# A change to a kernel

A Trainium2 kernel in raw Bass. Each change is traced through the code before it is run; then its result is given, and at the end why.

## The inputs

From the reference program:

~~~python
kernel_name = 'mk_adaln_ffn_d4_seqx_r4_2518c5'
~~~

The reference program's inputs, by name, type and shape:

~~~text
x: float32 [4, 512, 512]
fside_BxSxS_0: float32 [4, 512, 512]
cond_512: float32 [4, 128]
L0_cond_w: float32 [512]
L0_cond_u: float32 [512]
L0_ffn_w1: float32 [2048, 512]
L0_ffn_b1: float32 [2048]
L0_ffn_ln_g: float32 [2048]
L0_ffn_ln_b: float32 [2048]
L0_ffn_w2: float32 [512, 2048]
L0_ffn_b2: float32 [512]
L1_cond_w: float32 [512]
L1_cond_u: float32 [512]
L1_ffn_w_up: float32 [1024, 512]
L1_ffn_w_down: float32 [512, 1024]
L2_cond_w: float32 [512]
L2_cond_u: float32 [512]
L2_ffn_W_gate: float32 [8, 512]
L2_ffn_w_gate_proj: float32 [8, 512, 256]
L2_ffn_w_up_proj: float32 [8, 512, 256]
L2_ffn_w_down_proj: float32 [8, 256, 512]
L3_cond_w: float32 [512]
L3_cond_u: float32 [512]
L3_ffn_SU_ug: float32 [512]
L3_ffn_SU_dp: float32 [2048]
L3_ffn_Wscale_ug: float32 [4096]
L3_ffn_Wscale_dp: float32 [512]
L3_ffn_W_up: float32 [2048, 512]
L3_ffn_W_gate: float32 [2048, 512]
L3_ffn_W_down: float32 [512, 2048]
~~~

## The kernel

This version passes the check below. Parts that the changes do not touch are left out, as marked.

~~~python
from contextlib import ExitStack
import concourse.bass as bass
from concourse import mybir
F32 = mybir.dt.float32
F32R = mybir.dt.float32r
BF16 = mybir.dt.bfloat16
F16 = mybir.dt.float16
U32 = mybir.dt.uint32
ALU = mybir.AluOpType
ACT = mybir.ActivationFunctionType
AXIS = mybir.AxisListType
ds = bass.ds
P = 128
LAYERS = 4
BATCH, TIME, CH = 4, 512, 512
TOK = BATCH * TIME
CT = CH // P
# ... lines 18 to 23 stand in the diff
NCHUNK = 8
HT = CHUNK // P
GU = CT * CHUNK
DN = HT * CH
WCOLS = 2 * GU + DN
# ... lines 29 to 32 left out
ROUTE_CONSTANTS = (("before", P), ("number", P), ("index", EXPERTS), ("lane", 1), ("token", TILES), ("of_expert", EXPERTS), ("block_of_expert", 1))
ROUTE_COLS = sum(width for _, width in ROUTE_CONSTANTS)
# ... lines 35 to 46 left out
    def at(self, i):
        return self.sem, self.start + (i + 1) * self.step
# ... lines 49 to 51 left out
class Core:
# ... lines 53 to 69 left out
    def sb(self, scope, name, shape, dtype):
        return scope.enter_context(self.nc.sbuf_tensor(name, shape, dtype))
    def pair(self, scope, name, shape, dtype):
        return [self.sb(scope, f"{name}{s}", shape, dtype) for s in range(2)]
    def banks(self, scope, name, shape, dtype=F32):
        return scope.enter_context(self.nc.psum_tensor(name, shape, dtype))
# ... lines 76 to 79 left out
class Tables:
    def __init__(self, core, scope, c, d, bank):
        self.c, self.d, self.bank, self.events = c, d, bank, core.event
        sb = lambda n, k: core.sb(scope, n, [P, k], F32)
# ... lines 84 to 86 left out
        self.loaded, self.constants, self.tf_sum = core.event("tab_loaded", 16), core.event("tab_constants"), core.event("tab_cond_sum")
# ... lines 88 to 93 left out
    def cond_sum(self, eng):
        eng.wait_ge(*self.loaded.at(4))
        eng.wait_ge(*self.constants.at(0))
        eng.matmul(self.bank[:, 0:BATCH], self.c["ones"][:, :], self.cond[:, :], start=True, stop=True).then_inc(*self.tf_sum.inc)
    def functions(self, eng):
        eng.wait_ge(*self.constants.at(0))
# ... lines 100 to 105 left out
    def set_constants(self, eng):
# ... lines 107 to 114 left out
        eng.memset(c["ones"][:, :], 1.0).then_inc(*self.constants.inc)
# ... lines 116 to 118 left out
        eng.tensor_copy(c["H128"][:, :], self.h128[:, :])
# ... lines 120 to 144 left out
class WholeTransform:
# ... lines 146 to 154 left out
    def product(self, eng, i, p):
        eng.wait_ge(*self.loaded[p].at(i // 2))
        if i >= 1:
            eng.wait_ge(*self.out_done.at(i - 1))
        eng.matmul(self.bank[:, :], self.h[:, :], self.a[p][:, :], start=True, stop=True).then_inc(*self.multiplied.inc)
    def evacuate(self, eng, i, p):
# ... lines 161 to 163 left out
        eng.activation(self.out[p][:, :], self.bank[:, :], ACT.Copy).then_inc(*self.out_done.inc)
# ... lines 165 to 187 left out
class Wkv:
    def __init__(self, core, scope, c, d, out, layer, slots, gate=None, preloads=(), banks=(),
                 first=0, count=UNITS, tiles=None, added=()):
        self.preloads, self.layer, self.c, self.banks = preloads, layer, c, banks
        self.core, self.slots, self.gate, self.count = core, slots, gate, count
# ... lines 193 to 206 left out
    def E(self, name):
        return self.e.setdefault(name, self.core.event(self.tag + name))
# ... lines 209 to 321 left out
    def den_on_tensor(self, eng, i, p):
# ... lines 323 to 326 left out
        if i >= 1:
            eng.wait_ge(*self.E("num_out" if len(self.banks) == 1 and "num" not in self.added else "den_out").at(i - 1))
        parts = (self.eu, self.fd) if "both" in self.added else (self.eu, self.fd, self.bd)
        for t, part in enumerate(parts):
# ... lines 331 to 340 left out
        for t, part in enumerate((self.k, self.fn, self.bn)):
# ... lines 342 to 383 left out
    def take_den(self, eng, i, p):
        fd = self.fd[p][:, :]
        eng.wait_ge(*self.done("den", i))
        eng.activation(fd, self.banks[0][:, :] if self.banks else fd, ACT.Relu, bias=self.c["minus_tiny"][:, :]).then_inc(*self.E("den_out").inc)
# ... lines 388 to 393 left out
        eng.activation(r0, fd, ACT.Ln, bias=self.c["tiny"][:, :]).then_inc(*self.E("ln").inc)
    def take_num(self, eng, i, p):
        eng.wait_ge(*self.E("num").at(i))
        eng.activation(self.fn[p][:, :], self.banks[-1][:, :], ACT.Copy).then_inc(*self.E("num_out").inc)
# ... lines 398 to 400 left out
        eng.activation(r0, r0, ACT.Exp, scale=-1.0).then_inc(*self.E("recip").inc)
# ... lines 402 to 404 left out
    def newton(self, eng, i, p):
# ... lines 406 to 409 left out
        eng.scalar_tensor_tensor(fd, fd, 2.0, r0, ALU.subtract, ALU.mult).then_inc(*self.E("newton").inc)
    def quotient(self, eng, i, p):
        fn, fd = self.fn[p][:, :], self.fd[p][:, :]
        eng.wait_ge(*self.E("newton").at(i))
        eng.wait_ge(*(self.E("num_out").at(i) if self.banks and "num" not in self.added else self.done("num", i)))
        eng.scalar_tensor_tensor(fn, fn, self.neg_gain[:, ds(i, 1)], fd, ALU.mult, ALU.mult).then_inc(*self.E("ratio").inc)
    def gated(self, eng, i, p):
        fn = self.fn[p][:, :]
        eng.wait_ge(*self.E("ratio").at(i))
        eng.tensor_tensor(fn, self.gate[:, ds(i * TIME, TIME)], fn, ALU.mult).then_inc(*self.E("gated").inc)
    def store(self, eng, i, p):
        eng.wait_ge(*self.E("ratio" if self.gate is None else "gated").at(i))
# ... lines 422 to 427 left out
def front(core, c, d, z_out, down_mid):
# ... lines 429 to 431 left out
    E = lambda n: e.setdefault(n, core.event(f"front_{n}"))
# ... lines 433 to 436 left out
    with ExitStack() as s:
        gate = core.sb(s, "gate", [P, CT * TOK], F32)
# ... lines 439 to 460 left out
        def _(eng):
# ... lines 462 to 488 left out
        def _(eng):
# ... lines 490 to 509 left out
        def _(eng):
            def gates(slabs):
                for k in slabs:
                    eng.wait_ge(*x_in.at(k))
                    eng.activation(gate[:, k * TOK:(k + 1) * TOK], c["x"][:, k, :], ACT.Sigmoid).then_inc(*gate_done.inc)
                eng.preload_act_table_set(EXP_LN_TABLES)
# ... lines 516 to 540 left out
        def _(eng):
# ... lines 542 to 585 left out
def layer0(core, c, d, z_in, wkv_out, tern):
    nc = core.nc
    e = {}
    def E(name):
        return e.setdefault(name, core.event(f"l0_{name}"))
# ... lines 591 to 599 left out
    with ExitStack() as s:
        pair = lambda n, w, dt=F32: core.pair(s, f"l0_{n}_", [P, w], dt)
# ... lines 602 to 607 left out
        diag = [core.sb(s, "l0_diag", [P, P], F32)] * 2
# ... lines 609 to 617 left out
        w = Wkv(core, s, c, d, wkv_out, 1, 2, preloads=("recip",),
                banks=[core.banks(s, f"l0_wkv{k}", [P, TIME]) for k in range(2)])
# ... lines 620 to 624 left out
        def _(eng):
# ... lines 626 to 655 left out
        def _(eng):
# ... lines 657 to 680 left out
            def up(i, p):
# ... lines 682 to 688 left out
            def cols_of_q2(i, p):
                eng.wait_ge(*E("qm2").at(i))
                eng.wait_ge(*E("silu").at(up_to_last(i + 2)))
# ... lines 692 to 728 left out
        def _(eng):
# ... lines 730 to 736 left out
            def q1_cols(i, p):
                eng.wait_ge(*E("cols_of_q1").at(i))
                if i >= 2:
                    eng.wait_ge(*E("up").at(i - 2))
                eng.activation(qt1[p][:, :], p_t[:, :], ACT.Identity, bias=c["neg_of_half"][:, :]).then_inc(*E("qt1").inc)
            def diagonal(i, p):
                eng.wait_ge(*E("rdq1").at(i))
                if i >= 1:
                    eng.wait_ge(*E("up").at(i - 1))
                eng.activation(diag[p][:, :], c["ident"][:, :], ACT.Identity, scale=rdq1[p][:, :]).then_inc(*E("diag").inc)
            def silu(i, p):
                eng.wait_ge(*E("up").at(i))
                eng.wait_ge(*E("dq1").at(i))
                if i >= 2:
                    eng.wait_ge(*E("t").at(i - 2))
                    eng.wait_ge(*E("ss3").at(i - 2))
                eng.activation(a[p][:, :], p_a[:, :], ACT.Silu, scale=dq1[p][:, :]).then_inc(*E("silu").inc)
            def gelu(i, p):
                eng.wait_ge(*E("silu").at(i))
# ... lines 756 to 807 left out
        def _(eng):
# ... lines 809 to 838 left out
            def inverse1(i, p):
                eng.wait_ge(*E("iv1").at(i))
                if i >= 2:
                    eng.wait_ge(*E("diag").at(i - 2))
# ... lines 843 to 862 left out
        def _(eng):
# ... lines 864 to 917 left out
            eng.tensor_copy(ident16[:, :], c["ident"][:, :]).then_inc(*ident16_ready.inc)
# ... lines 919 to 959 left out
def layer1(core, c, d, ratio, wkv_out, down_mid, down_full, load_up):
    nc = core.nc
    e = {}
    def E(name):
        return e.setdefault(name, core.event(f"l1_{name}"))
    OT = FF1 // P
    r_in = core.dma_event("l1_ratio_loaded")
    with ExitStack() as s:
        pair = lambda n, w, dt=F32: core.pair(s, f"l1_{n}_", [P, w], dt)
        col = lambda n: core.pair(s, f"l1_{n}_", [P, 1], F32)
        rt, gate = pair("rt", CH), pair("gate", CH)
# ... lines 971 to 978 left out
        p_u = core.banks(s, "l1_pu", [P, FF1])
        p_g = core.banks(s, "l1_pg", [P, FF1])
# ... lines 981 to 992 left out
        w = Wkv(core, s, c, d, wkv_out, 2, 2, preloads=("recip",), added=("both", "later", "num"),
                banks=[core.banks(s, "l1_wkv", [P, TIME])])
        block = s.enter_context(nc.Block())
        @block.sync
        def _(eng):
# ... lines 998 to 1020 left out
        def _(eng):
# ... lines 1022 to 1036 left out
            def up(i, p):
# ... lines 1038 to 1046 left out
                last.then_inc(*E("up").inc)
# ... lines 1048 to 1103 left out
        def _(eng):
# ... lines 1105 to 1110 left out
            def q1_cols(i, p):
                eng.wait_ge(*E("cols_of_q1").at(i))
                if i >= 2:
                    eng.wait_ge(*E("up").at(i - 2))
                eng.activation(qt1[p][:, :], p_t[:, :], ACT.Identity, bias=c["neg_of_half"][:, :]).then_inc(*E("qt1").inc)
            def relu_h(i, p):
                eng.wait_ge(*E("up").at(i))
                if i >= 2:
                    eng.wait_ge(*E("difference").at(i - 2))
                eng.activation(h[p][:, :], p_u[:, :], ACT.Relu).then_inc(*E("relu").inc)
# ... lines 1121 to 1123 left out
            def split_h(i, p):
# ... lines 1125 to 1129 left out
                eng.activation(hh[p][:, :], sums[p][:, :], ACT.Copy).then_inc(*E("hh").inc)
# ... lines 1131 to 1141 left out
            def gate_row(i, p):
                if i >= 2:
                    eng.wait_ge(*E("rows_of_z").at(i - 2))
                eng.activation(t3(gate[p][:, :]), x_tile(i), ACT.Sigmoid).then_inc(*E("gate").inc)
            def q2_cols(i, p):
# ... lines 1147 to 1149 left out
                eng.activation(qt2[p][:, :], p_u[:, :], ACT.Identity, bias=c["neg_of_half"][:, :]).then_inc(*E("qt2").inc)
# ... lines 1151 to 1180 left out
        def _(eng):
# ... lines 1182 to 1189 left out
        def _(eng):
            def gated(i, p):
                eng.wait_ge(*r_in[p].at(i // 2))
                eng.wait_ge(*E("gate").at(i))
                eng.tensor_tensor(z[p][:, :], gate[p][:, :], rt[p][:, :], ALU.mult).then_inc(*E("z").inc)
# ... lines 1195 to 1201 left out
            def differences(i, p):
# ... lines 1203 to 1206 left out
                eng.tensor_tensor(sums[p][:, FF1 // 2:], first, second, ALU.subtract).then_inc(*E("difference").inc)
# ... lines 1208 to 1239 left out
            def low_h(i, p):
# ... lines 1241 to 1243 left out
                eng.tensor_tensor(hl[p][:, :], sums[p][:, :], hh[p][:, :].bitcast(F32), ALU.subtract).then_inc(*E("hl").inc)
            def max2(i, p):
# ... lines 1246 to 1248 left out
                eng.tensor_reduce(m2[p][:, :], p_g[:, :], AXIS.X, ALU.max, apply_absolute_value=True).then_inc(*E("m2").inc)
# ... lines 1250 to 1255 left out
            eng.tensor_copy(ident16[:, :], c["ident"][:, :]).then_inc(*ident16_ready.inc)
            hadamard_blocks(eng, H_built, H, c["H128"], 1)
            for j in range(TILES + 4):
# ... lines 1259 to 1276 left out
                for i in due(j, 0, TILES):
                    gated(i, i % 2)
# ... lines 1279 to 1296 left out
class LayerStart:
    def __init__(self, core, scope, d, up_front):
        self.d, self.flat = d, up_front[:, :, :].rearrange("p k n -> p (k n)")
        self.raw = self.flat[:, 0:WCOLS]
        rows = [self.flat[:, WCOLS + t * CH:WCOLS + (t + 1) * CH] for t in range(TPB + CT + HT)]
        self.parts, self.g, self.h = rows[0:TPB], rows[TPB:TPB + CT], rows[TPB + CT:]
# ... lines 1303 to 1310 stand in the diff
                          (self.su[:, :, :].rearrange("p b t -> p (b t)"), "su_dp"), (self.su_ug[:, :], "su_ug")):
            eng.dma_start(dst, self.d[name]).then_inc(*self.in_.inc)
    def load_weights(self, eng, i):
        eng.dma_start(self.raw[:, 0:2 * GU], self.d["gated"][ds(i * (P // BATCH), P), :]).then_inc(*self.w_in.inc)
        eng.dma_start(self.raw[:, 2 * GU:].rearrange("p (h n) -> p h n", h=HT),
                      self.d["down3"][ds(i * (CHUNK // BATCH), CHUNK), :]
                      .rearrange("(h p) n -> p h n", p=P)).then_inc(*self.w2_in[i // BATCH % 2].inc)
class LayerInput:
    def __init__(self, core, scope, c, d, ratio, banks, spare, start):
        self.core, self.c, self.d, self.ratio = core, c, d, ratio
        self.zhi = core.sb(scope, "zhi3", [P, CT, TOK], F32R)
        self.zlo = core.sb(scope, "zlo3", [P, CT, TOK], F32R)
        self.g = start.g
# ... lines 1324 to 1330 stand in the diff
        self.gathered = core.queue_event("in3_gathered", 2 * TPB)
    def E(self, name):
        return self.e.setdefault(name, self.core.event(f"in3_{name}"))
    def high(self, i):
        return self.zhi[:, :, i * TIME:(i + 1) * TIME]
    def low(self, i):
        return self.zlo[:, :, i * TIME:(i + 1) * TIME]
    def x(self, n):
        return self.c["x"][:, n % CT, n // CT * TIME:(n // CT + 1) * TIME]
    def load_ratio(self, eng, i):
# ... lines 1341 to 1343 left out
        eng.dma_start(self.high(i).bitcast(F32), ratio[:, :, i * TIME:(i + 1) * TIME]).then_inc(*self.ratio_in[i].inc)
# ... lines 1345 to 1351 left out
    def diagonals(self, eng, i):
        if i >= 1:
            eng.wait_ge(*self.E("cols_of_y").at(CT * (i - 1) + CT - 1))
# ... lines 1355 to 1361 stand in the diff
        for t in range(TPB):
            eng.wait_ge(*self.gathered[i % 2 * TPB + t].at(i // 2 * 2 + 1))
# ... lines 1364 to 1405 stand in the diff
    def z(self, eng, n):
        k, g = n % CT, self.g[n % CT][:, :]
        if k == 0:
            eng.wait_ge(*self.ratio_in[n // CT].at(0))
# ... lines 1410 to 1419 stand in the diff
        self.residual(eng, n + 1)
# ... lines 1421 to 1437 stand in the diff
    def E(name, step=1):
        return e.setdefault(name, core.event(f"moe_{name}", step))
    ZRS, GATES, ROWS, ZTS, ZCS, HS, OUTS = UNITS, 4, 7, 4, 3, 3, 3
    const_in = E("constants", 16)
# ... lines 1442 to 1445 left out
    DOWN_PIECES, DOWN_PIECE = 4, HT * EXPERTS * CH // 4
# ... lines 1447 to 1450 left out
    with ExitStack() as s:
        up_back = core.sb(s, "moe_up_back", [P, CT // 2, EXPERTS * WCOL], F32)
        up = [t[:, k, :] for t in (up_front, up_back) for k in range(CT // 2)]
        down_w = core.sb(s, "moe_down", [P, HT * EXPERTS * CH], F32)
        turn = core.sb(s, "rt_turn", [P, CT, P + EXPERTS], F32)
        consts = core.sb(s, "rt_consts", [P, ROUTE_COLS], F32)
        columns_of, at = {}, 0
        for name, width in ROUTE_CONSTANTS:
            columns_of[name], at = consts[:, at:at + width], at + width
        before, number, index, lane = (columns_of[n] for n in ("before", "number", "index", "lane"))
# ... lines 1461 to 1467 left out
        of_batch_sum, mask = core.sb(s, "rt_of_batch", [P, EXPERTS], F32), [small(f"mask{p}_", 8) for p in range(2)]
        apart = core.sb(s, "rt_apart", [P, TILES], F32)
        chosen, moved = (core.sb(s, f"rt_{n}", [P, 2, TILES, EXPERTS], F32) for n in ("chosen", "moved"))
        so_far = [core.sb(s, f"rt_so_far{b}", [P, EXPERTS], F32) for b in range(BATCH + 1)]
        weight, source = c["moe_weight"], c["moe_source"]
# ... lines 1473 to 1483 left out
        banks = [psum[:, k * 512:(k + 1) * 512] for k in range(8)]
        turned = psum[:, :].rearrange("p (t k n) -> p t k n", t=TPB, k=CT)
# ... lines 1486 to 1514 left out
        def _(eng):
            def load_ratio(n):
                eng.dma_start(zr[n][:, :], ratio[:, ds((n % CT * BATCH + n // CT) * TIME, TIME)]).then_inc(*ratio_in[n].inc)
            def load_up(k):
                eng.dma_start(up[CT // 2 + k], d["moe_up"][:, ds((CT // 2 + k) * EXPERTS * WCOL, EXPERTS * WCOL)]).then_inc(*back_in.inc)
# ... lines 1520 to 1548 left out
            eng.wait_ge(*E("x_plus_z").at(UNITS - 1))
            for j in range(TURNS + 2):
# ... lines 1551 to 1568 left out
                if j == TURNS:
                    eng.wait_ge(*E("gate_up").at(NB - 1))
# ... lines 1571 to 1576 left out
        def _(eng):
# ... lines 1578 to 1632 left out
            def gate_up(j):
                if j == 0:
                    eng.wait_ge(*up_in.at(UP_AHEAD - 1))
                    eng.wait_ge(*back_in.at(CT // 2 - 1))
                eng.wait_ge(*E("zc").at(j))
                if j >= 2:
                    eng.wait_ge(*E("silu").at(j - 2))
                    eng.wait_ge(*E("h").at(j - 2))
                for k in range(CT):
                    last = eng.matmul(p_gu[j % 2][:, :], zc[j % ZCS][:, k * P:(k + 1) * P], up[k][:, ds(columns[j], WCOL)],
                                      start=k == 0, stop=k == CT - 1)
                    if k == 1 and j + 1 < NB:
                        columns[j + 1] = column(j + 1)
                last.then_inc(*E("gate_up").inc)
# ... lines 1647 to 1722 left out
        def _(eng):
            def gate(n):
                if n >= GATES:
                    eng.wait_ge(*E("z").at(n - GATES))
                eng.activation(g[n % GATES][:, :], x_unit(n), ACT.Sigmoid).then_inc(*E("gate").inc)
            def weights():
                eng.wait_ge(*E("apart").at(0))
                for k, sign in ((0, 1.0), (1, -1.0)):
                    eng.activation(weight[:, :, k], apart[:, :], ACT.Sigmoid, scale=sign).then_inc(*E("weight").inc)
            def take_in_slot(b):
                eng.wait_ge(*E("in_slots").at(b))
                eng.activation(in_slot[:, b, :].rearrange("p (a n) -> p a n", a=2), p_slots[b], ACT.Copy).then_inc(*E("in_slot").inc)
            def rows(b):
# ... lines 1736 to 1738 left out
                for t in range(TPB):
# ... lines 1740 to 1744 left out
                    eng.activation(zrow[i % ROWS][:, :].rearrange("p (k n) -> p k n", k=CT), turned[:, t, :, 0:P], ACT.Copy).then_inc(*E("zrow").inc)
            def take_z(j):
                eng.wait_ge(*E("cols_of_z").at(j))
                if j >= ZCS:
                    eng.wait_ge(*E("gate_up").at(j - ZCS))
                eng.activation(zc[j % ZCS][:, :], p_zt[j % 2][:, :], ACT.Copy).then_inc(*E("zc").inc)
            def silu(j):
                eng.wait_ge(*E("gate_up").at(j))
                if j >= HS:
                    eng.wait_ge(*E("cols_of_h").at(j - HS))
                eng.activation(sg[j % HS][:, :], p_gu[j % 2][:, 0:EXP_H], ACT.Silu).then_inc(*E("silu").inc)
            def take_h(j):
# ... lines 1757 to 1759 left out
                eng.activation(hc[j % 2][:, :], p_ht[j % 2][:, 0:EXP_H], ACT.Copy).then_inc(*E("hc").inc)
            def out(j):
# ... lines 1762 to 1764 left out
                eng.activation(eo[j % OUTS][:, :], p_eo[j % 2][:, :], ACT.Copy).then_inc(*E("eo").inc)
# ... lines 1766 to 1833 left out
        def _(eng):
# ... lines 1835 to 1865 left out
        def _(eng):
            def z(n):
                eng.wait_ge(*ratio_in[n % ZRS].at(n // ZRS))
                eng.wait_ge(*E("gate").at(n))
# ... lines 1870 to 1914 left out
            def weights_apart():
                eng.tensor_tensor(apart[:, :], top[:, :, 0], top[:, :, 1], ALU.subtract).then_inc(*E("apart").inc)
            def tables():
                link = lambda ins: links(eng, ins, links.n)
                eng.wait_ge(*E("counts").at(0))
                eng.tensor_tensor(count[:, :], p_count[:, 0:EXPERTS], first_slot[:, :], ALU.subtract).then_inc(*E("counted").inc)
# ... lines 1921 to 1945 left out
            def hidden(j):
                eng.wait_ge(*E("silu").at(j))
                eng.tensor_tensor(sg[j % HS][:, :], p_gu[j % 2][:, EXP_H:], sg[j % HS][:, :], ALU.mult).then_inc(*E("h").inc)
# ... lines 1949 to 1952 left out
            eng.tensor_scalar(so_far[0][:, :], index, float(TOK // P), None, ALU.mult).then_inc(*E("so_far").inc)
            eng.tensor_scalar(first_slot[:, :], index, float(TOK), None, ALU.mult).then_inc(*E("first_slot").inc)
# ... lines 1955 to 1975 left out
            eng.wait_ge(*E("x_plus_z").at(UNITS - 1))
            w.set_ends(eng)
            for j in range(TURNS + 1):
# ... lines 1979 to 2010 left out
                for n in block_of(j, 0, 3):
                    hidden(n)
                for n in block_of(j, 0, 4):
                    hidden(n)
# ... lines 2015 to 2024 left out
    def over(eng, *what):
        for name in what:
# ... lines 2027 to 2031 left out
            elif name == "sources":
                eng.wait_ge(*E("sources").at(0))
                for k in range(2):
                    eng.wait_ge(*E("weight").at(k))
            elif name in ("ratio", "newton"):
                eng.wait_ge(*w.E(name).at(UNITS - 1))
# ... lines 2038 to 2040 left out
def gated_ffn(core, c, d, ratio, block, before, start):
    nc = core.nc
    e = {}
    def E(name, step=1):
        return e.setdefault(name, core.event(f"ffn3_{name}", step))
# ... lines 2046 to 2051 stand in the diff
        hf = start.h
        hh = [core.pair(s, f"ffn3_hh{t}_", [P, TIME], F32R) for t in range(HT)]
        hl = [core.pair(s, f"ffn3_hl{t}_", [P, TIME], F32R) for t in range(HT)]
        ws, su, out_s = start.ws, start.su, start.out_s
        gate_s = core.sb(s, "ffn3_gate_scale", [P, NCHUNK, BATCH], F32)
        up_s = core.sb(s, "ffn3_up_scale", [P, NCHUNK, BATCH], F32)
        gate_c = core.pair(s, "ffn3_gate_chunk", [P, HT], F32)
# ... lines 2059 to 2064 stand in the diff
            return parts[slot // BATCH][:, at:at + P]
        @block.sync
        def _(eng):
            def load(i, slot):
                if slot % BATCH:
                    return
                if i >= BATCH:
                    eng.wait_ge(*w_lo.at(i // BATCH - 1))
                start.load_weights(eng, i)
            def send_out(i, slot):
                if i >= N - BATCH:
                    eng.wait_ge(*E("x").at(i))
                    b = i - (N - BATCH)
# ... lines 2078 to 2080 left out
            for j in range(N + 6):
                if j == 1:
                    before(eng, "ratios")
                for i in due(j, 0, BATCH):
                    inp.load_ratio(eng, i)
                for i in due(j, 0, N):
                    if i:
                        load(i, i % U)
                for i in due(j, BATCH + 1, N):
                    send_out(i, i % U)
            eng.wait_ge(*out_sent.at(BATCH - 1))
        @block.scalar
        def _(eng):
            def high(i, slot):
                if slot % BATCH:
                    return
                eng.wait_ge(*w_in.at(i // BATCH))
                eng.wait_ge(*w2_in[slot // BATCH].at(i // U))
                if i >= U:
                    eng.wait_ge(*E("down").at(i - U + BATCH - 1))
# ... lines 2101 to 2106 stand in the diff
                    eng.wait_ge(*E(f"hh{t}").at(i - 1))
                    eng.wait_ge(*E(f"hl{t}").at(i - 1))
                if slot % BATCH == 0:
                    eng.wait_ge(*E("chunk_scale").at(i // BATCH))
                scale = gate_c[slot // BATCH][:, t:t + 1]
                eng.activation(hf[t], p_g[t][:, :], ACT.Silu, scale=scale).then_inc(*E(f"silu{t}").inc)
            def high_h(i, slot, t):
                eng.wait_ge(*E(f"h{t}").at(i))
                if i >= 2:
                    eng.wait_ge(*E("down").at(i - 2))
# ... lines 2117 to 2150 stand in the diff
                if slot % BATCH:
                    return
                eng.wait_ge(*w_hi.at(i // BATCH))
                eng.tensor_tensor(wl[slot // BATCH][:, :], raw[:, :], wh[slot // BATCH][:, :].bitcast(F32),
                                  ALU.subtract).then_inc(*w_lo.inc)
            def low_h(i, slot):
                for t in range(HT):
                    eng.wait_ge(*E(f"hh{t}").at(i))
                    eng.tensor_tensor(hl[t][slot % 2][:, :], hf[t], hh[t][slot % 2][:, :].bitcast(F32),
                                      ALU.subtract).then_inc(*E(f"hl{t}").inc)
            before(eng, "results", "sources")
            for b in range(BATCH):
                inp.gather(eng, b)
            for i in range(N):
                low_h(i, i % U)
                if i == 2:
                    low(BATCH, BATCH)
                if i % BATCH == 1 and i > BATCH and i + 3 < N:
                    low(i + 3, (i + 3) % U)
        @block.tensor
        def _(eng):
# ... lines 2172 to 2184 stand in the diff
                        n += 1
                last.then_inc(*E(done).inc)
            def gate_up(i, slot):
                for t in range(HT):
                    product(i, slot, "gate", t)
                    product(i, slot, "up", t)
# ... lines 2191 to 2196 stand in the diff
                    n = 0
                    for k in range(HT):
                        for w, h in ((wh, hh), (wh, hl), (wl, hh)):
                            last = eng.matmul(p_o[:, o, :], chunk_w(w, slot, "down", k, o), h[k][slot % 2][:, :],
# ... lines 2201 to 2245 stand in the diff
                    eng.wait_ge(*E("silu1").at(i - U + BATCH - 1))
                eng.tensor_copy(gate_c[slot // BATCH][:, :], gate_s[:, :, :].rearrange("p b t -> p (b t)")[:, ds(i, HT)]).then_inc(*E("chunk_scale").inc)
            def hidden(i, slot, t):
                eng.wait_ge(*E(f"up{t}").at(i))
                eng.wait_ge(*E(f"silu{t}").at(i))
                if i >= 1:
                    eng.wait_ge(*E(f"hl{t}").at(i - 1))
                    eng.wait_ge(*E(f"hh{t}").at(i - 1))
                scale = up_s[:, :, :].rearrange("p b t -> p (b t)")[:, ds(i - slot % BATCH + t, 1)]
                eng.scalar_tensor_tensor(hf[t], p_u[t][:, :], scale, hf[t],
                                         ALU.mult, ALU.mult).then_inc(*E(f"h{t}").inc)
            def add(i, slot):
                tb = slot % BATCH
                x = c["x"][:, :, tb * TIME:(tb + 1) * TIME]
                eng.wait_ge(*E("down").at(i))
                if i >= 1:
                    eng.wait_ge(*E("x").at(i - 1))
                for o in range(CT):
                    last = eng.scalar_tensor_tensor(x[:, o, :], p_o[:, o, :], out_s[:, o:o + 1], x[:, o, :],
                                                    ALU.mult, ALU.add)
                last.then_inc(*E("x").inc)
            def first_low():
                eng.wait_ge(*w_hi.at(0))
                eng.tensor_tensor(wl[0][:, :], raw[:, :], wh[0][:, :].bitcast(F32), ALU.subtract).then_inc(*w_lo.inc)
            inp.diagonals(eng, 0)
            before(eng, "results")
            link = Chain(core, "ffn_scales_chain", 1)
            eng.tensor_scalar(gate_s[:, :, 0:HT], ws[:, 1, :, :], CH ** -0.5, None, ALU.mult)
            eng.tensor_scalar(out_s[:, :], out_s[:, :], FF3 ** -0.5, None, ALU.mult)
            link(eng, eng.tensor_tensor(up_s[:, :, 0:HT], ws[:, 0, :, :], su[:, :, :], ALU.mult), 0)
# ... lines 2276 to 2308 stand in the diff
        core = Core(nc, ctx)
        ratio = nc.dram_tensor("ratio", [P, LAYERS * CT * TOK], F32).ap()
        down_mid, down_full = (nc.dram_tensor(n, [FF3, CH], F32).ap() for n in ("down3_mid", "down3_full"))
# ... lines 2312 to 2315 left out
        sb = lambda n, shape, dt=F32: core.sb(ctx, n, shape, dt)
        c = {
            "ident": sb("ident", [P, P]), "ones": sb("ones", [P, P]),
# ... lines 2319 to 2321 left out
            "H128": sb("H128", [P, P], F32R),
# ... lines 2323 to 2326 left out
        constants = sb("constants", [P, 7])
        for k, n in enumerate(("neg_round", "pos_round", "minus_half", "tiny", "minus_tiny", "neg_of_half", "pos_round16")):
            c[n] = constants[:, k:k + 1]
# ... lines 2330 to 2339 left out
        with ExitStack() as s:
# ... lines 2341 to 2343 left out
            for j, name in enumerate(("wut", "wdt")):
# ... lines 2345 to 2416 left out
~~~

## The check

Each version is built for the chip and then run in the instruction-level simulator with its race detector on. The run must end, and the outputs must be finite and agree with the reference within bounds. A version can fail by a data race, a semaphore race, a deadlock, NaN or inf, wrong values, a read of memory that it has not written, or a refusal by the build. The simulator fills memory that was never written with NaN and refuses most reads of bytes that still belong to an earlier tile.

## Change 1, to the kernel above

~~~diff
--- before.py
+++ after.py
@@ -18,6 +18,7 @@
 TILES = TOK // P
 TPB = TIME // P
 UNITS = CT * BATCH
+AS_MADE = (2, 0, 3, 1)
 FF0, FF1, FF3 = 2048, 1024, 2048
 EXPERTS, EXP_H = 8, 256
 CHUNK = EXP_H
@@ -1303,8 +1304,9 @@
         sb = lambda n, shape, dt=F32: core.sb(scope, n, shape, dt)
         self.ws, self.su = sb("ffn3_ws", [P, 2, NCHUNK, HT]), sb("ffn3_su", [P, NCHUNK, HT])
         self.out_s, self.su_ug = sb("ffn3_out_scale", [P, CT]), sb("in3_su", [P, CT])
-        self.minus_H = sb("in3_minus_H", [P, P], F32R)
-        self.diag = [[sb(f"in3_diag{k}_{t}", [P, P]) for t in range(TPB)] for k in range(2)]
+        diag = sb("in3_diag", [P, 2, TPB, P])
+        self.diag = [[diag[:, k, t, :] for t in range(TPB)] for k in range(2)]
+        self.spare = diag[:, 0, :, :].rearrange("p t n -> p (t n)")
         self.in_, self.w_in, self.w2_in = core.event("ffn3_constants", 16), core.event("ffn3_weights_loaded", 16), core.dma_event("ffn3_down_loaded")
     def load_scales(self, eng):
         for dst, name in ((self.ws[:, :, :, :].rearrange("p a b t -> p (a b t)"), "wscale_ug"), (self.out_s[:, :], "wscale_dp"),
@@ -1324,7 +1326,7 @@
         self.banks = banks
         self.ratio_in = [core.event(f"in3_ratio{b}", 16) for b in range(BATCH)]
         self.e = {}
-        self.minus_H, self.su, self.diag = start.minus_H, start.su_ug, start.diag
+        self.su, self.diag, self.spare = start.su_ug, start.diag, start.spare
         own = [start.parts, [core.sb(scope, f"in3_part{t}", [P, CH], F32)[:, :] for t in range(TPB)]]
         lent = [[spare[k][:, t * CH:(t + 1) * CH].bitcast(F32) for t in range(TPB)] for k in range(2)]
         self.parts = [own, lent]
@@ -1355,7 +1357,7 @@
         for t in range(TPB):
             for k in range(2):
                 weight = self.c["moe_weight"][:, i * TPB + t, k:k + 1]
-                last = eng.tensor_scalar(self.diag[k][t][:, :], self.c["ident"][:, :], weight, None, ALU.mult)
+                last = eng.tensor_scalar(self.diag[k][t], self.c["ident"][:, :], weight, None, ALU.mult)
         last.then_inc(*self.E("diag").inc)
     def cols_of_y(self, eng, i):
         eng.wait_ge(*self.E("diag").at(i))
@@ -1364,42 +1366,21 @@
             for o in range(CT):
                 for k in range(2):
                     last = eng.matmul(self.banks[:, o, t * P:(t + 1) * P], self.parts[i % 2][k][t][:, o * P:(o + 1) * P],
-                                      self.diag[k][t][:, :], start=k == 0, stop=k == 1)
+                                      self.diag[k][t], start=k == 0, stop=k == 1)
                 if t == TPB - 1:
                     last.then_inc(*self.E("cols_of_y").inc)
-    def fwht(self, eng, i):
-        eng.wait_ge(*self.E("minus_H").at(0))
-        eng.wait_ge(*self.E("x").at(CT * i + CT - 1))
-        for k in range(CT):
-            eng.wait_ge(*self.E("z_low").at(CT * i + k))
-            for j in range(CT):
-                h = self.minus_H if (k & j).bit_count() % 2 else self.c["H128"]
-                for t, part in enumerate((self.high(i), self.low(i))):
-                    last = eng.matmul(self.banks[:, j, :], h[:, :], part[:, k, :],
-                                      start=(k + t == 0), stop=(k == CT - 1 and t == 1))
-                if k == CT - 1:
-                    last.then_inc(*self.E("fwht").inc)
     def gate(self, eng, n):
         eng.wait_ge(*self.E("x").at(n))
         if n >= CT:
-            eng.wait_ge(*self.E("z_low").at(n - CT))
+            eng.wait_ge(*self.E("z_low").at(n // CT * CT - 1))
         eng.activation(self.g[n % CT][:, :], self.x(n), ACT.Sigmoid).then_inc(*self.E("gate").inc)
-    def z_high(self, eng, n):
-        eng.wait_ge(*self.E("z").at(n))
-        eng.activation(self.high(n // CT)[:, n % CT, :], self.g[n % CT][:, :], ACT.Copy).then_inc(*self.E("z_high").inc)
-    def gate_and_round(self, eng, i):
-        n = CT * i
-        self.gate(eng, n)
+    def gates(self, eng, i):
         for k in range(CT):
-            if k + 1 < CT:
-                self.gate(eng, n + k + 1)
-            self.z_high(eng, n + k)
-    def round_transformed(self, eng, i):
-        for j in range(CT):
-            eng.wait_ge(*self.E("fwht").at(CT * i + j))
-            eng.activation(self.high(i)[:, j, :], self.banks[:, j, :], ACT.Copy).then_inc(*self.E("high").inc)
-    def constants(self, eng):
-        eng.tensor_scalar(self.minus_H[:, :], self.c["H128"][:, :].bitcast(F32), -1.0, None, ALU.mult).then_inc(*self.E("minus_H").inc)
+            self.gate(eng, CT * i + k)
+    def z_high(self, eng, i):
+        for m, k in enumerate(AS_MADE):
+            eng.wait_ge(*self.E("outer").at(CT * i + m))
+            eng.activation(self.high(i)[:, k, :], self.transformed(k), ACT.Copy).then_inc(*self.E("z_high").inc)
     def residual(self, eng, n):
         eng.wait_ge(*self.E("cols_of_y").at(n))
         eng.tensor_tensor(self.x(n), self.x(n), self.banks[:, n % CT, :], ALU.add).then_inc(*self.E("x").inc)
@@ -1410,10 +1391,29 @@
         eng.wait_ge(*self.E("gate").at(n))
         ratio = self.high(n // CT)[:, k, :].bitcast(F32)
         eng.scalar_tensor_tensor(g, g, self.su[:, k:k + 1], ratio, ALU.mult, ALU.mult).then_inc(*self.E("z").inc)
-    def z_low(self, eng, n):
-        k, g = n % CT, self.g[n % CT][:, :]
-        eng.wait_ge(*self.E("z_high").at(n))
-        eng.tensor_tensor(self.low(n // CT)[:, k, :], g, self.high(n // CT)[:, k, :].bitcast(F32), ALU.subtract).then_inc(*self.E("z_low").inc)
+    def inner(self, eng, i, pair):
+        eng.wait_ge(*self.E("z").at(CT * i + 2 * pair + 1))
+        if pair:
+            eng.wait_ge(*self.E("inner").at(CT * i + 1))
+        even, odd = (self.g[2 * pair + k][:, :] for k in range(2))
+        apart = self.g[1] if pair else self.spare
+        eng.tensor_tensor(apart, even, odd, ALU.subtract).then_inc(*self.E("inner").inc)
+        eng.tensor_tensor(even, even, odd, ALU.add).then_inc(*self.E("inner").inc)
+    def transformed(self, k):
+        return self.g[(0, 1, 3, 2)[k]][:, :]
+    def outer(self, eng, i):
+        eng.wait_ge(*self.E("inner").at(CT * i + CT - 1))
+        g = [t[:, :] for t in self.g]
+        eng.tensor_tensor(g[3], g[0], g[2], ALU.subtract).then_inc(*self.E("outer").inc)
+        eng.tensor_tensor(g[0], g[0], g[2], ALU.add).then_inc(*self.E("outer").inc)
+        eng.wait_ge(*self.E("outer").at(CT * i + 1))
+        eng.tensor_tensor(g[2], self.spare, g[1], ALU.subtract).then_inc(*self.E("outer").inc)
+        eng.tensor_tensor(g[1], self.spare, g[1], ALU.add).then_inc(*self.E("outer").inc)
+    def z_low(self, eng, i):
+        for m, k in enumerate(AS_MADE):
+            eng.wait_ge(*self.E("z_high").at(CT * i + m))
+            eng.tensor_tensor(self.low(i)[:, k, :], self.transformed(k), self.high(i)[:, k, :].bitcast(F32),
+                              ALU.subtract).then_inc(*self.E("z_low").inc)
     def gated(self, eng, i):
         n = CT * i
         self.residual(eng, n)
@@ -1421,17 +1421,13 @@
         self.z(eng, n)
         self.residual(eng, n + 2)
         self.z(eng, n + 1)
-        self.z_low(eng, n)
         self.residual(eng, n + 3)
         self.z(eng, n + 2)
-        self.z_low(eng, n + 1)
+        self.inner(eng, i, 0)
         self.z(eng, n + 3)
-        self.z_low(eng, n + 2)
-        self.z_low(eng, n + 3)
-    def low_transformed(self, eng, i):
-        for j in range(CT):
-            eng.wait_ge(*self.E("high").at(CT * i + j))
-            eng.tensor_tensor(self.low(i)[:, j, :], self.banks[:, j, :], self.high(i)[:, j, :].bitcast(F32), ALU.subtract).then_inc(*self.E("low").inc)
+        self.inner(eng, i, 1)
+        self.outer(eng, i)
+        self.z_low(eng, i)
 def experts(core, c, d, ratio, ratio3, up_front, up_in, block, start):
     nc = core.nc
     e = {}
@@ -2046,6 +2042,8 @@
     N, U = NCHUNK * BATCH, 2 * BATCH
     w_in, w2_in, consts, out_sent = start.w_in, start.w2_in, start.in_, core.event("out_sent", 16)
     w_hi, w_lo = E("weights_hi"), E("weights_lo")
+    PIECES = 2 * GU // TIME
+    turned, turned_hi, turned_lo = E("weights_turned"), E("turned_hi"), E("turned_lo")
     with ExitStack() as s:
         raw, wh = start.raw, core.pair(s, "ffn3_wh", [P, WCOLS], F32R)
         wl = core.pair(s, "ffn3_wl", [P, WCOLS], F32R)
@@ -2059,6 +2057,8 @@
         p_g = [core.banks(s, f"ffn3_pg{t}", [P, TIME]) for t in range(HT)]
         p_u = [core.banks(s, f"ffn3_pu{t}", [P, TIME]) for t in range(HT)]
         p_o = core.banks(s, "ffn3_po", [P, CT, TIME])
+        p_w = [p_g[0], p_u[0], p_g[1], p_u[1]]
+        piece = lambda t, n: t[:, n * TIME:(n + 1) * TIME]
         inp = LayerInput(core, s, c, d, ratio, p_o, (wh[1], wl[1]), start)
         def chunk_w(parts, slot, which, k, o):
             at = {"gate": k * CHUNK, "up": GU + k * CHUNK, "down": 2 * GU + k * CH}[which] + o * P
@@ -2101,6 +2101,10 @@
                 elif i == BATCH:
                     eng.wait_ge(*inp.E("cols_of_y").at(UNITS - 1))
                 eng.activation(wh[slot // BATCH][:, :], raw[:, :], ACT.Copy).then_inc(*w_hi.inc)
+            def high_turned(m):
+                for n in range(PIECES):
+                    eng.wait_ge(*turned.at(PIECES * m + n))
+                    eng.activation(piece(wh[m % 2], n), p_w[n][:, :], ACT.Copy).then_inc(*turned_hi.inc)
             def silu(i, slot, t):
                 eng.wait_ge(*E(f"gate{t}").at(i))
                 if i >= 1:
@@ -2117,34 +2121,28 @@
                     eng.wait_ge(*E(f"hl{t}").at(i - 2))
                 eng.activation(hh[t][slot % 2][:, :], hf[t], ACT.Copy).then_inc(*E(f"hh{t}").inc)
             high(0, 0)
-            inp.gate_and_round(eng, 0)
-            inp.round_transformed(eng, 0)
-            silu(0, 0, 0)
-            high_h(0, 0, 0)
-            inp.gate_and_round(eng, 1)
-            silu(0, 0, 1)
-            high_h(0, 0, 1)
-            inp.round_transformed(eng, 1)
-            silu(1, 1, 0)
-            high_h(1, 1, 0)
-            inp.gate_and_round(eng, 2)
-            silu(1, 1, 1)
-            high_h(1, 1, 1)
-            inp.round_transformed(eng, 2)
-            silu(2, 2, 0)
-            high_h(2, 2, 0)
-            inp.gate_and_round(eng, 3)
-            silu(2, 2, 1)
-            high_h(2, 2, 1)
-            inp.round_transformed(eng, 3)
+            high_turned(0)
+            inp.gates(eng, 0)
+            inp.z_high(eng, 0)
+            for i in range(1, BATCH):
+                inp.gates(eng, i)
+                for t in range(HT):
+                    silu(i - 1, i - 1, t)
+                inp.z_high(eng, i)
+                for t in range(HT):
+                    high_h(i - 1, i - 1, t)
             high(BATCH, BATCH)
-            for i in range(3, N):
+            for i in range(BATCH - 1, N):
                 for t in range(HT):
                     silu(i, i % U, t)
                 for t in range(HT):
                     high_h(i, i % U, t)
+                if i == BATCH - 1:
+                    high_turned(1)
                 if i % BATCH == 1 and i + 3 < N:
                     high(i + 3, (i + 3) % U)
+                if i % BATCH == 2 and i + 2 < N:
+                    high_turned((i + 2) // BATCH)
         @block.gpsimd
         def _(eng):
             def low(i, slot):
@@ -2172,13 +2170,15 @@
             def product(i, slot, which, t):
                 tok = slice(slot % BATCH * TIME, (slot % BATCH + 1) * TIME)
                 ps, free, done = (p_g[t], f"silu{t}", f"gate{t}") if which == "gate" else (p_u[t], f"h{t}", f"up{t}")
-                eng.wait_ge(*w_lo.at(i // BATCH))
+                eng.wait_ge(*turned_lo.at(PIECES * (i // BATCH) + PIECES - 1))
+                if i % BATCH == 3 and i >= BATCH and i + 1 < N:
+                    eng.wait_ge(*turned_lo.at(PIECES * (i // BATCH + 1) + p_w.index(ps)))
                 if i >= 1:
                     eng.wait_ge(*E(free).at(i - 1))
                 n = 0
-                for k in range(CT):
+                for m, k in enumerate(AS_MADE):
                     if i < BATCH:
-                        eng.wait_ge(*inp.E("low").at(CT * i + k))
+                        eng.wait_ge(*inp.E("z_low").at(CT * i + m))
                     for part, z in ((wh, inp.zhi), (wh, inp.zlo), (wl, inp.zhi)):
                         last = eng.matmul(ps[:, :], chunk_w(part, slot, which, k, t), z[:, k, tok],
                                           start=(n == 0), stop=(n == 3 * CT - 1))
@@ -2191,6 +2191,7 @@
             def down(i, slot):
                 for t in range(HT):
                     eng.wait_ge(*E(f"hl{t}").at(i))
+                eng.wait_ge(*w_lo.at(i // BATCH))
                 if i >= 1:
                     eng.wait_ge(*E("x").at(i - 1))
                 for o in range(CT):
@@ -2201,45 +2202,47 @@
                                               start=(n == 0), stop=(n == 3 * HT - 1))
                             n += 1
                 last.then_inc(*E("down").inc)
+            def turn_weights(m, i):
+                eng.wait_ge(*w_lo.at(m))
+                for n in range(PIECES):
+                    if i is not None:
+                        eng.wait_ge(*E(("silu", "h")[n % 2] + str(n // 2)).at(i))
+                    for t, part in enumerate((wh, wl)):
+                        last = eng.matmul(p_w[n][:, :], c["H128"][:, :], piece(part[m % 2], n), start=t == 0, stop=t == 1)
+                    last.then_inc(*turned.inc)
             def next_cols(i):
-                eng.wait_ge(*inp.E("low").at(CT * i - 1))
+                eng.wait_ge(*inp.E("x").at(CT * i - 1))
                 inp.cols_of_y(eng, i)
             before(eng, "zc", "h", "hc", "eo")
+            turn_weights(0, None)
             inp.cols_of_y(eng, 0)
-            inp.fwht(eng, 0)
-            product(0, 0, "gate", 0)
-            product(0, 0, "up", 0)
             next_cols(1)
-            product(0, 0, "gate", 1)
-            product(0, 0, "up", 1)
-            inp.fwht(eng, 1)
+            gate_up(0, 0)
             product(1, 1, "gate", 0)
+            next_cols(2)
             product(1, 1, "up", 0)
-            next_cols(2)
             product(1, 1, "gate", 1)
+            product(1, 1, "up", 1)
             eng.wait_ge(*inp.E("x").at(CT * 2 + CT - 1))
             down(0, 0)
-            product(1, 1, "up", 1)
-            eng.wait_ge(*E("x").at(0))
-            inp.fwht(eng, 2)
             product(2, 2, "gate", 0)
             product(2, 2, "up", 0)
+            eng.wait_ge(*E("x").at(0))
             next_cols(3)
             product(2, 2, "gate", 1)
+            product(2, 2, "up", 1)
             eng.wait_ge(*inp.E("x").at(CT * 3 + CT - 1))
             down(1, 1)
-            product(2, 2, "up", 1)
-            eng.wait_ge(*E("x").at(1))
-            inp.fwht(eng, 3)
             for i in range(3, N + 1):
                 if i < N:
                     gate_up(i, i % U)
-                if i == 3:
-                    eng.wait_ge(*inp.E("low").at(UNITS - 1))
                 down(i - 1, (i - 1) % U)
+                if i == BATCH - 1:
+                    turn_weights(1, i)
+                if i % BATCH == 2 and i >= BATCH and i + 2 < N:
+                    turn_weights((i + 2) // BATCH, i)
         @block.vector
         def _(eng):
-            inp.constants(eng)
             eng.wait_ge(*consts.at(3))
             def chunk_scale(i, slot):
                 if i >= U:
@@ -2276,33 +2279,34 @@
             eng.tensor_scalar(up_s[:, :, 0:HT], up_s[:, :, 0:HT], CH ** -0.5, None, ALU.mult).then_inc(*E("scales").inc)
             eng.wait_ge(*E("scales").at(0))
             chunk_scale(0, 0)
+            def low_turned(m):
+                for n in range(PIECES):
+                    eng.wait_ge(*turned_hi.at(PIECES * m + n))
+                    eng.tensor_tensor(piece(wl[m % 2], n), p_w[n][:, :], piece(wh[m % 2], n).bitcast(F32),
+                                      ALU.subtract).then_inc(*turned_lo.inc)
             first_low()
+            low_turned(0)
             inp.gated(eng, 0)
             inp.diagonals(eng, 1)
-            inp.low_transformed(eng, 0)
-            hidden(0, 0, 0)
-            inp.gated(eng, 1)
-            inp.diagonals(eng, 2)
-            hidden(0, 0, 1)
-            inp.low_transformed(eng, 1)
-            hidden(1, 1, 0)
-            inp.gated(eng, 2)
-            inp.diagonals(eng, 3)
-            add(0, 0)
-            hidden(1, 1, 1)
-            inp.low_transformed(eng, 2)
-            hidden(2, 2, 0)
-            inp.gated(eng, 3)
-            add(1, 1)
-            hidden(2, 2, 1)
-            inp.low_transformed(eng, 3)
-            for i in range(3, N + 1):
+            for i in range(1, BATCH):
+                inp.gated(eng, i)
+                if i + 1 < BATCH:
+                    inp.diagonals(eng, i + 1)
+                for t in range(HT):
+                    hidden(i - 1, i - 1, t)
+                if i >= 2:
+                    add(i - 2, i - 2)
+            for i in range(BATCH - 1, N + 1):
                 if i < N:
                     if i % BATCH == 0:
                         chunk_scale(i, i % U)
                     for t in range(HT):
                         hidden(i, i % U, t)
                 add(i - 1, (i - 1) % U)
+                if i == BATCH - 1:
+                    low_turned(1)
+                if i % BATCH == 2 and i >= BATCH and i + 2 < N:
+                    low_turned((i + 2) // BATCH)
 def build(nc, d, out):
     ctx = ExitStack()
     with ctx:
~~~

### Trace

**Step 1. The diff, in order.**
- `AS_MADE = (2, 0, 3, 1)` is new.
- `minus_H` goes. Eight `diag` tensors become one `[P, 2, TPB, P]`, and `spare` is its k=0 half, 512 fp32 columns.
- `fwht`, `round_transformed`, `constants` and `low_transformed` go, with events `minus_H`, `fwht`, `high`, `low`.
- `gate` waits on the last `z_low` of the previous batch. `z_high` and `z_low` are per batch.
- `inner` and `outer` are new: a 4-point butterfly over `g[0..3]` and `spare`.
- `turned`, `turned_hi`, `turned_lo` and `p_w = [p_g[0], p_u[0], p_g[1], p_u[1]]` are new. GU = 4*256 = 1024, so PIECES = 2048/512 = 4.
- The orders on scalar, tensor and vector are rewritten.

**Step 2. The algebra.** The old `fwht` gave out_j = sum over k of (-1)^popcount(k&j) H128 z_k. The new code moves H128 to the weights: `matmul(p_w[n], c["H128"], piece(part, n))` gives H128ᵀ(wh+wl) per 512 columns. The old product applied H128 as lhsT too, so moving it to the weights needs symmetry, which a Hadamard matrix of this kind has. Gate and up occupy columns 0..2047, exactly four pieces; each k block has its rows on partitions. Down columns stay unturned.

Butterfly by hand: spare = z0-z1, g0 = z0+z1, g1 = z2-z3, g2 = z2+z3. Then g3 = z0+z1-z2-z3 (j=2), g0 = the full sum (j=0), g2 = z0-z1-z2+z3 (j=3), g1 = z0-z1+z2-z3 (j=1). `(0, 1, 3, 2)[k]` maps j=2 to g3 and j=3 to g2, and the order made is 2,0,3,1. Values agree.

**Step 3. Does the butterfly order its own accesses?** `inner` waits `z` at CT*i+2*pair+1, so inputs have landed. Pair 1 overwrites g1 after waiting `inner` at CT*i+1, when both pair-0 reads are done. `outer` waits `inner` at CT*i+3, so spare, g0, g1, g2 are visible. The third op overwrites g2 after waiting `outer` at CT*i+1. Unwaited: `even = even + odd` directly behind a reader of `even`, likewise g0 and the final g1. These are write-after-read on one Vector queue. The Trainium skill says ScalarE, VectorE and GpSimdE queues are strict FIFO. The VectorE page's warning concerns read-after-write, which is waited everywhere here. Whether the detector agrees is a small remaining risk.

**Step 4. `spare` aliases `diag[0]`.** Could `inner(i, 0)` overwrite diagonals still read by `cols_of_y(i)`? In `gated`, `residual(n + 3)` precedes it and waits `cols_of_y` at CT*i+3, carried by the last matmul (t outermost, o = 3). MATMULs complete in program order, so every diag read is over. In reverse, `diagonals(i+1)` rewrites the half after `z_low(i)`, which waited `z_high` 4i+3, hence `outer` 4i+3, the last read of spare. Closed both ways.

**Step 5. g and zhi reuse.** `gate(n)` for n = 4..7 waits `z_low` at 3; all readers of g, scalar included, precede that. `high(i)` holds the ratio until `z_high`, which waits `outer`, after all four `z`. The tensor wait `z_low` at CT*i+m follows the same `AS_MADE` index.

**Step 6. First turn of weights.** `turn_weights(0, None)` waits `w_lo` 0, issued by `first_low` after `w_hi` 0. `turned` is on the second matmul, so both `wh[0]` and `wl[0]` pieces are read before scalar overwrites `wh[0]`. Vector waits `turned_hi` n, then reads the bank and writes `wl[0]`; scalar and vector therefore never share a bank at once. `product(0)` waits `turned_lo` 3. Prior users of these PSUM banks: `before(eng, "zc", "h", "hc", "eo")` names the readers of p_zt, p_gu, p_ht and p_eo, and `silu` precedes `h`. The body handling those names is left out.

**Step 7. Start-up deadlock.** Tensor: turn 0, cols 0, cols 1 (needs x 3, diag 1), gate_up(0), gate0(1), cols 2, up0(1), gate1(1), up1(1), down(0).
Vector: low_turned(0), gated(0), diag 1, gated(1), diag 2, hidden(0).
Scalar: high_turned(0), gates(0), z_high(0), gates(1), silu(0), z_high(1), high_h(0).
gates(1) needs cols 1, issued before gate_up(0). silu(0) needs gate_up(0), which needs `z_low` 3. z_low(1) needs z_high(1), behind silu(0): reached. gate0(1) needs `z_low` 7: reached. cols 2 needs diag 2: after gated(1). up0(1) needs h0(0): next on vector.
Batch 2: gates(2) needs cols 2; silu(1) needs gate1(1) and hl(0), all issued earlier. add(0) follows hidden(1), and down(0) is already issued.
Batch 3: `E("x")` 0 precedes cols 3, so p_o has been read. Scalar's silu(2,1) needs gate1(2), after cols 3; diag 3 comes before hidden(1) on vector. No cycle.

**Step 8. p_o sharing.** down(0) waits x 11, cols 3 waits add(0), down(1) waits x 15. With `fwht` gone the dropped wait on `x` 1 has no user; down(2) waits `x` 1 itself.

**Step 9. Second chunk.** `high(4)` waits `cols_of_y` 15, so the parts lent from `wh[1]`, `wl[1]` are finished. `turn_weights(1, 3)` waits silu0, h0, silu1, h1 at 3 for n = 0..3, matching `p_w`. Scalar reaches high_turned(1) after high_h(3), vector after add(2); down(2) precedes the turn. product(4) waits `turned_lo` 7.

**Step 10. Middle and last.** i=5: `high(8)` waits down(3), the last reader of `wh[0]`; gpsimd `low(8)` follows `w_hi`. i=6: tensor turns m=2 after down(5), gated by silu/h at 6; scalar after high_h(6), vector after add(5). product(7) uses `wh[1]` and waits `turned_lo` at 8 + index of its bank, so its PSUM is drained. product(8) waits 11. The last turn is i=26, m=7, on all three engines; i=30 fails `i + 2 < N`, and i=31 fails `i + 1 < N`.

**Step 11. Legality.** Turn operands are F32R on both sides, written as F32R; output is one 2 KiB bank, started and stopped per piece. `low_turned` has one PSUM input. Start's SBUF shrinks by 512 bytes per partition. Five events are added and four removed; the allocator's lines are left out.

**Step 12. Weighing.** No fault was found. The riskiest access is `spare` over `diag[0]`, closed by `eng.wait_ge(*self.E("cols_of_y").at(n))` in `residual`. Next is the unwaited same-queue overwrite in `inner` and `outer`. The forecast is a pass, with a data race as the leftover risk.

Verdict before the run: it passes the check (chance of passing: 79 in 100).

### Result

The version passed the check. It also gave the right result on a Trainium2 chip.

## Why change 1 passed

A near version deadlocked:

~~~text
DeadlockException: Deadlock detected!
simulate(): machine quiescent with 54 timeline(s) still parked — deadlock:
  core 0 I-12956: parked on SemWait { wait: SyncWait { sync_type: semaphore, id: 207, ant_name: Some("ffn3_weights_lo"), wait_mode: sem_ge_imm, wait_value: Some(2), wait_reg: None }, receive_overhead_ns: 0 }
  core 0 I-13027: parked on SemWait { wait: SyncWait { sync_type: semaphore, id: 232, ant_name: Some("ffn3_h0"), wait_mode: sem_ge_imm, wait_value: Some(1), wait_reg: None }, receive_overhead_ns: 8 }
[cut]
~~~

From that version to this one:

~~~diff
--- before.py
+++ after.py
@@ -2121,8 +2121,4 @@
                     eng.wait_ge(*E(f"hl{t}").at(i - 2))
                 eng.activation(hh[t][slot % 2][:, :], hf[t], ACT.Copy).then_inc(*E(f"hh{t}").inc)
-            def silu_and_high(i):
-                for t in range(HT):
-                    silu(i, i % U, t)
-                    high_h(i, i % U, t)
             high(0, 0)
             high_turned(0)
@@ -2131,6 +2127,9 @@
             for i in range(1, BATCH):
                 inp.gates(eng, i)
-                silu_and_high(i - 1)
+                for t in range(HT):
+                    silu(i - 1, i - 1, t)
                 inp.z_high(eng, i)
+                for t in range(HT):
+                    high_h(i - 1, i - 1, t)
             high(BATCH, BATCH)
             for i in range(BATCH - 1, N):
~~~

The easiest place to break was the start-up order between the scalar and vector queues. On vector, `gated(1)` ends in `z_low`, which waits `z_high`; only after it does vector issue `hidden(0, …)`, which increments `h0`. Scalar must therefore issue `inp.z_high(eng, i)` before any `high_h(i - 1, …)`, whose first wait is `eng.wait_ge(*E(f"h{t}").at(i))`.

This version does so: both `silu` calls, then `z_high`, then both `high_h` calls. Those `silu` calls wait on gate products of batch i - 1, for batch 0 on `chunk_scale`, and from batch 1 on `hh` and `hl` of the batch before; none of these needs `z_high` of batch i.

The near version called `silu_and_high(i - 1)` first. At i = 1, scalar parks in `high_h(0, 0, 0)` on `h0` at value 1. Vector, inside `gated(1)`, needs `z_high` at indices 4 to 7, still behind that wait, so `hidden(0, 0, 0)` never issues.

The message prints that wait: `ffn3_h0`, value 1, I-13027. The parked wait for `ffn3_weights_lo` 2 is likely downstream: chunk 1's low part needs `high(BATCH, BATCH)`, later on the same scalar queue. The message names no pair, and its list is cut.

The rule comes from the code's waits plus the Trainium skill's PSUM page: the ScalarE and VectorE queues are strict FIFO.

The trace in hindsight. The forecast was right. Step 7 decided it: "z_low(1) needs z_high(1), behind silu(0): reached", with scalar's `high_h(0)` listed after `z_high(1)`. That is the order whose reversal deadlocked the near version, although step 12 ranked the `spare` alias as riskier. The pass settles step 3's doubt for the simulator's detector: the unwaited same-queue overwrites in `inner` and `outer` raise no race there. It also settles step 2's assumed symmetry of H128, whose construction is left out, within the check's bounds. Step 6 rested on the left-out body of `before`, and step 11 on left-out allocator lines. The right result on a chip was reported separately.

To carry over. When work is interleaved across two in-order queues, check for each blocking wait that its producer does not sit, on the other queue, behind a wait for something issued later on the first: here `high_h` on `h0` against `z_low` on `z_high`.
